# A change to a kernel

A Trainium2 kernel in Tile. Each change is traced through the code before it is run; then its result is given, and at the end why.

## The inputs

From the reference program:

~~~python
kernel_name = 'mk_hybrid_d1_jaxref_r8_591ad9'
~~~

The reference program's inputs, by name, type and shape:

~~~text
L0_attn_a_hidden_states: float32 [8, 512, 128]
L0_attn_a_ln_weight: float32 [128]
L0_attn_a_ln_bias: float32 [128]
L0_attn_a_k_weight: float32 [512, 128]
L0_attn_a_q_weight: float32 [512, 128]
L0_attn_a_bias: float32 [128]
L0_attn_b_w_qkv: float32 [384, 128]
L0_attn_b_w_out: float32 [128, 128]
L0_ffn_gate_w: float32 [128, 8]
L0_ffn_gate_b: float32 [8]
L0_ffn_w1: float32 [8, 128, 512]
L0_ffn_b1: float32 [8, 512]
L0_ffn_w2: float32 [8, 512, 128]
L0_ffn_b2: float32 [8, 128]
L0_ffn_ws1: float32 [128, 512]
L0_ffn_bs1: float32 [512]
L0_ffn_ws2: float32 [512, 128]
L0_ffn_bs2: float32 [128]
~~~

## The kernel

This version passes the check below.

~~~python
import math
from contextlib import ExitStack
import concourse.bass as bass
import concourse.tile as tile
from concourse import mybir
from concourse.masks import make_identity
from concourse._compat import with_exitstack
F32 = mybir.dt.float32
F32R = mybir.dt.float32r
BF16 = mybir.dt.bfloat16
I32 = mybir.dt.int32
AF = mybir.ActivationFunctionType
ALU = mybir.AluOpType
AX = mybir.AxisListType
PSUM = bass.MemoryType.PSUM
SP = mybir.EngineType.SP
PE = mybir.EngineType.PE
ACT = mybir.EngineType.Activation
DVE = mybir.EngineType.DVE
POOL = mybir.EngineType.Pool
P = 128
NB = 8
T = 4
S = P * T
NT = NB * T
TOK = NB * S
I = 512
IC = I // P
E = 8
HID = 512
HC = HID // P
NH = 16
HD = P // NH
RT = 256
NTILE = 2 * TOK // RT + E - 1
REG = TOK + RT
ROWS = E * REG + (E - 1) * RT
CX = P + 2
PR = RT * E // P
YROWS = 2 * TOK + 4 * P * PR
W_2 = HID
B_2 = W_2 + HID
B_1 = B_2 + P
NW = B_1 + HC
S_MAX = 1.0 - 1e-06
LN_EPS = 1e-05
LN2_EPS = 1e-12
THREE = ((0, 0), (0, 1), (1, 0))
@with_exitstack
def model_kernel(
    ctx: ExitStack,
    tc: tile.TileContext,
    hidden: bass.AP,
    ln_w: bass.AP,
    ln_b: bass.AP,
    k_w: bass.AP,
    q_w: bass.AP,
    a_bias: bass.AP,
    w_qkv: bass.AP,
    w_out: bass.AP,
    gate_w: bass.AP,
    gate_b: bass.AP,
    w1: bass.AP,
    b1: bass.AP,
    w2: bass.AP,
    b2: bass.AP,
    ws1: bass.AP,
    bs1: bass.AP,
    ws2: bass.AP,
    bs2: bass.AP,
    out: bass.AP,
):
    nc = tc.nc
    const = ctx.enter_context(tc.tile_pool(name="const", bufs=1))
    work = ctx.enter_context(tc.tile_pool(name="work", bufs=2))
    small = ctx.enter_context(tc.tile_pool(name="small", bufs=3))
    ps_mm = ctx.enter_context(tc.tile_pool(name="ps_mm", bufs=3, space=PSUM))
    ps_y = ctx.enter_context(tc.tile_pool(name="ps_y", bufs=2, space=PSUM))
    ps_tr = ctx.enter_context(tc.tile_pool(name="ps_tr", bufs=2, space=PSUM))
    ps_one = ctx.enter_context(tc.tile_pool(name="ps_one", bufs=1, space=PSUM))
    def fixed(shape, name, dt=F32):
        return const.tile(shape, dt, tag=name, name=name)
    pairs = [fixed([P, 2, T, P], f"x{g}") for g in range(NB // 2)]
    x = [pairs[b // 2][:, b % 2] for b in range(NB)]
    def load_x(b):
        nc.sync.dma_start(out=x[b], in_=hidden[b].rearrange("(p t) d -> p t d", t=T))
    load_x(0)
    kw = fixed([P, IC, P], "kw")
    nc.sync.dma_start(out=kw, in_=k_w.rearrange("(p c) d -> p c d", c=IC))
    load_x(1)
    lnw_bc = fixed([P, P], "lnw_bc")
    nc.sync.dma_start(out=lnw_bc, in_=ln_w.partition_broadcast(P))
    lnb_bc = fixed([P, P], "lnb_bc")
    nc.sync.dma_start(out=lnb_bc, in_=ln_b.partition_broadcast(P))
    bias_bc = fixed([P, P], "bias_bc")
    nc.sync.dma_start(out=bias_bc, in_=a_bias.partition_broadcast(P))
    qw = fixed([P, IC, P], "qw")
    nc.sync.dma_start(out=qw, in_=q_w.rearrange("(p c) d -> p c d", c=IC))
    for b in range(2, NB):
        load_x(b)
    gw_sb = fixed([P, E], "gw_sb")
    nc.sync.dma_start(out=gw_sb, in_=gate_w)
    gb_bc = fixed([P, E], "gb_bc")
    nc.sync.dma_start(out=gb_bc, in_=gate_b.partition_broadcast(P))
    b1_rows = fixed([(E + 1) * HC, P], "b1_rows")
    nc.sync.dma_start(out=b1_rows[: E * HC], in_=b1.rearrange("e (c p) -> (e c) p", p=P))
    nc.sync.dma_start(out=b1_rows[E * HC :], in_=bs1.rearrange("(c p) -> c p", p=P))
    ws1_sb = work.tile([P, HID], F32, tag="xn", name="ws1_sb")
    nc.sync.dma_start(out=ws1_sb, in_=ws1)
    ws2_sb = fixed([P, HC, P], "ws2_sb")
    nc.sync.dma_start(out=ws2_sb, in_=ws2.rearrange("(c p) d -> p c d", p=P))
    wr = fixed([P, E, NW], "wr")
    nc.sync.dma_start(out=wr[:, :, :W_2], in_=w1.rearrange("e d f -> d e f"))
    for e in range(E):
        nc.sync.dma_start(
            out=wr[:, e, W_2:B_2].rearrange("p (c d) -> p c d", c=HC),
            in_=w2[e].rearrange("(c p) d -> p c d", p=P),
        )
        nc.sync.dma_start(out=wr[:, e, B_2:B_1], in_=b2[e].partition_broadcast(P))
    bs2_bc = fixed([P, P], "bs2_bc")
    nc.sync.dma_start(out=bs2_bc, in_=bs2.partition_broadcast(P))
    wqkv_rows = fixed([P, 3, P], "wqkv_rows")
    nc.sync.dma_start(out=wqkv_rows, in_=w_qkv.rearrange("(j p) d -> p j d", p=P))
    wout_rows = fixed([P, P], "wout_rows")
    nc.sync.dma_start(out=wout_rows, in_=w_out)
    ident = fixed([P, P], "ident")
    make_identity(nc, ident)
    def constant(value, name, n=1):
        t = fixed([P, n], name)
        nc.gpsimd.memset(t, value)
        return t
    one = constant(1.0, "one")
    half = constant(-0.5, "half", 2 * T)
    zero = constant(0.0, "zero")
    scrap = fixed([P, 1], "scrap")
    alpha = (2.0 / math.pi) ** 1.125
    sq_bias = constant(alpha * math.pi / 4.0, "sq_bias")
    def within(t, first, last):
        for base, channel, pattern in (first, last):
            nc.gpsimd.affine_select(
                out=t, in_=t, compare_op=ALU.is_ge, fill=0.0, base=base,
                pattern=pattern, channel_multiplier=channel,
            )
    def numbers(shape, pattern, name, base=0, channel=0):
        t = fixed(shape, name)
        nc.gpsimd.iota(
            t, pattern=pattern, base=base, channel_multiplier=channel,
            allow_small_or_imprecise_dtypes=True,
        )
        return t
    before = fixed([P, P], "before", BF16)
    nc.gpsimd.memset(before, 1.0)
    nc.gpsimd.affine_select(
        out=before, in_=before, compare_op=ALU.is_ge, fill=0.0, base=-1,
        pattern=[[1, P]], channel_multiplier=-1,
    )
    ones = fixed([P, P], "ones", BF16)
    nc.gpsimd.memset(ones, 1.0)
    rank = numbers([P, E], [[-1, E]], "rank", base=E)
    expert = numbers([P, E], [[1, E]], "expert")
    region = numbers([P, E], [[REG, E]], "region")
    limits = numbers([P, TOK // RT], [[RT, TOK // RT]], "limits")
    tiles = numbers([P, NTILE], [[1, NTILE]], "tiles")
    tile_row = numbers([P, NTILE], [[RT, NTILE]], "tile_row")
    token2 = numbers([P, NB, T], [[2 * S, NB], [2, T]], "token2", channel=2 * T)
    upto = fixed([P, E, E], "upto")
    nc.gpsimd.memset(upto, 1.0)
    nc.gpsimd.affine_select(
        out=upto, in_=upto, compare_op=ALU.is_ge, fill=0.0, base=0,
        pattern=[[1, E], [-1, E]], channel_multiplier=0,
    )
    mask = fixed([P, NH, HD], "mask")
    nc.gpsimd.memset(mask, 1.0)
    within(mask, (0, 1, [[-HD, NH], [0, HD]]), (HD - 1, -1, [[HD, NH], [0, HD]]))
    own = fixed([P, E], "own")
    nc.gpsimd.memset(own, 1.0)
    within(own, (0, 1, [[-P // E, E]]), (P // E - 1, -1, [[P // E, E]]))
    row0 = numbers([P, 1], [[0, 1]], "row0", channel=PR)
    shift = fixed([P, E], "shift")
    nc.vector.tensor_scalar(shift, expert, float(REG - RT), None, op0=ALU.mult)
    nc.vector.tensor_mul(shift, shift, own)
    pad0 = fixed([P, 1], "pad0")
    nc.vector.tensor_reduce(pad0, shift, AX.X, ALU.add)
    nc.vector.tensor_add(pad0, pad0, row0)
    pad = fixed([P, PR, CX], "pad")
    nc.gpsimd.memset(pad, 0.0)
    to2 = numbers([P, PR], [[2, PR]], "to2", base=2 * (TOK + P * PR), channel=2 * PR)
    nc.vector.tensor_copy(pad[:, :, P], to2)
    xs = [nc.dram_tensor(f"xs{i}", [ROWS, CX], F32).ap() for i in range(2)]
    ys = [nc.dram_tensor(f"ys{i}", [YROWS, P], F32).ap() for i in range(2)]
    for i in range(2):
        nc.sync.dma_start(
            out=xs[i][E * REG :].rearrange("(p r) c -> p r c", r=PR),
            in_=pad[: (E - 1) * RT // PR],
        )
    nc.vector.tensor_scalar_add(pad[:, :, P], to2, float(-2 * P * PR))
    def transposes(sources, name):
        n = sources[0].shape[0]
        pt = ps_tr.tile([P, S], F32, tag="tr", name=f"tr_{name}")
        for j, src in enumerate(sources):
            nc.tensor.transpose(pt[:, j * P : j * P + n], src, ident[:n, :n])
        return pt[:, : (len(sources) - 1) * P + n]
    def parts(dst, src):
        nc.scalar.copy(dst[:, 0], src)
        nc.vector.tensor_sub(dst[:, 1], src, dst[:, 0].bitcast(F32))
    def inverse_root(r, src, floor=None):
        if floor is not None:
            nc.vector.tensor_scalar_max(r, src, floor)
            src = r
        nc.gpsimd.tensor_tensor(r, src, half[:, : r.shape[-1]], op=ALU.pow)
    def column(what, name, n=T):
        return small.tile([P, n], F32, tag=f"{what}{n}", name=f"{what}_{name}")
    def stats(srcs, name):
        n = len(srcs)
        st = small.tile([P, n, 6], F32, tag=f"bnst{n}", name=f"st_{name}")
        mv = small.tile([P, n, 2], F32, tag=f"mv{n}", name=f"mv_{name}")
        for i, src in enumerate(srcs):
            nc.vector.bn_stats(st[:, i], src)
        for i in range(n):
            nc.vector.bn_aggr(mv[:, i], st[:, i])
        return mv
    def inverse_std(mv, name):
        r = column("rstd", name, mv.shape[1])
        nc.vector.tensor_scalar_add(r, mv[:, :, 1], LN_EPS)
        inverse_root(r, r)
        return r
    def normalise(engine, dsts, srcs, mv, r):
        for i, (dst, src) in enumerate(zip(dsts, srcs)):
            engine.tensor_scalar(
                dst, src, mv[:, i, 0:1], r[:, i : i + 1], op0=ALU.subtract, op1=ALU.mult
            )
    def tokens(t, blocks):
        return [t[:, j, i] for j in range(len(blocks)) for i in range(T)]
    kT = fixed([P, IC, P], "kT")
    def keys():
        ksq = spool.tile([P, IC, P], F32, tag="sq", name="ksq", bufs=1)
        nc.scalar.activation(ksq, kw, AF.Square)
        kss = column("ss", "k")
        nc.vector.tensor_reduce(kss, ksq, AX.X, ALU.add)
        rk = column("rn", "k")
        inverse_root(rk, kss, 1e-24)
        yield
        for c in range(IC):
            nc.vector.tensor_scalar_mul(kw[:, c], kw[:, c], rk[:, c : c + 1])
        nc.vector.tensor_copy(
            kT.rearrange("p c i -> p (c i)"), transposes([kw[:, c] for c in range(IC)], "k")
        )
        yield
    def queries(g):
        n = 2 * T
        wide = [P, 2, T, P]
        name = f"q{g}"
        q = spool.tile(wide, F32, tag="q", name=f"q_{g}", bufs=2)
        nc.vector.tensor_sub(q, pairs[g], pairs[g][:, :, :, 0:1].to_broadcast(wide))
        rows = tokens(q, range(2))
        mv = stats(rows, name)
        r = column("rstd", name, n)
        nc.vector.tensor_scalar(
            r, mv[:, :, 1], LN2_EPS, LN2_EPS * LN_EPS, op0=ALU.mult, op1=ALU.add
        )
        nc.vector.tensor_add(r, r, mv[:, :, 1])
        inverse_root(r, r)
        nc.vector.tensor_add(
            pairs[g], pairs[g], bias_bc[:, None, None, :].to_broadcast(wide)
        )
        yield
        normalise(nc.gpsimd, rows, rows, mv, r)
        nc.gpsimd.tensor_mul(q, q, lnw_bc[:, None, None, :].to_broadcast(wide))
        nc.gpsimd.tensor_add(q, q, lnb_bc[:, None, None, :].to_broadcast(wide))
        yield
        sq = spool.tile([P, P], F32, tag="sq1", name=f"sqq_{g}", bufs=1)
        ss = column("ss", name, n)
        for i, row in enumerate(rows):
            nc.vector.scalar_tensor_tensor(
                sq, in0=row, scalar=1.0, in1=row, op0=ALU.mult, op1=ALU.mult,
                accum_out=ss[:, i : i + 1],
            )
        rq = column("rn", name, n)
        inverse_root(rq, ss, 1e-24)
        yield
        nc.vector.tensor_mul(
            q.rearrange("p j t d -> p (j t) d"), q.rearrange("p j t d -> p (j t) d"),
            rq[:, :, None].to_broadcast([P, n, P]),
        )
        qT = spool.tile([P, 2, S], F32, tag="qT", name=f"qT_{g}", bufs=1)
        for j in range(2):
            nc.scalar.copy(qT[:, j], transposes(rows[j * T : (j + 1) * T], f"q{g}_{j}"))
        yield
        for j in range(2):
            b = 2 * g + j
            us[b] = spool.tile([P, IC, S], F32, tag="u", name=f"u_{b}", bufs=3)
            for c in range(IC):
                s_ps = ps_mm.tile([P, S], F32, tag="mm", name=f"s_{b}_{c}")
                nc.tensor.matmul(s_ps, lhsT=kT[:, c], rhs=qT[:, j], start=True, stop=True)
                nc.vector.tensor_scalar(
                    us[b][:, c], s_ps, -S_MAX, S_MAX, op0=ALU.max, op1=ALU.min
                )
            yield
    us = {}
    def logs(b):
        v = spool.tile([P, IC, S], F32, tag="v", name=f"v_{b}", bufs=2)
        nc.scalar.activation(v, us[b], AF.Ln, bias=one, scale=1.0)
        nc.scalar.activation(us[b], us[b], AF.Ln, bias=one, scale=-1.0)
        return v
    def log_ratio(b, v):
        nc.vector.tensor_sub(us[b], v, us[b])
    def angle(b):
        nc.scalar.activation(us[b], us[b], AF.Tanh, scale=0.25)
        nc.scalar.activation(us[b], us[b], AF.Arctan)
    def power(b, v, i):
        if i == 0:
            nc.scalar.activation(v, us[b], AF.Square, bias=sq_bias, scale=alpha)
        elif i < 3:
            nc.scalar.activation(v, v, AF.Square)
        else:
            nc.vector.scalar_tensor_tensor(
                v, in0=us[b], scalar=math.pi / 4.0, in1=v, op0=ALU.add, op1=ALU.mult
            )
    def mixed(b, v):
        x_ps = ps_y.tile([P, T, P], F32, tag="y", name=f"xps_{b}")
        for t in range(T):
            for c in range(IC):
                nc.tensor.matmul(
                    x_ps[:, t], lhsT=v[:, c, t * P : (t + 1) * P], rhs=qw[:, c],
                    start=(c == 0), stop=(c == IC - 1),
                )
        yield
        sq = spool.tile([P, T, P], F32, tag="sq", name=f"sqx_{b}", bufs=1)
        nc.scalar.activation(sq, x_ps, AF.Square)
        yield
        ss = column("ss", f"x{b}")
        nc.vector.tensor_reduce(ss, sq, AX.X, ALU.add)
        rx = column("rn", f"x{b}")
        inverse_root(rx, ss, 1e-24)
        yield
        for t in range(T):
            nc.vector.scalar_tensor_tensor(
                x[b][:, t], in0=x_ps[:, t], scalar=rx[:, t : t + 1], in1=x[b][:, t],
                op0=ALU.mult, op1=ALU.add,
            )
        yield
    b1T = fixed([P, (E + 1) * HC], "b1T")
    wqkvT = fixed([P, 3, P], "wqkvT")
    woutT = fixed([P, P], "woutT")
    gw_hl = fixed([P, 2, E], "gw_hl", F32R)
    ws1_hl = fixed([P, 2, HID], "ws1_hl", F32R)
    def lay_out():
        parts(gw_hl, gw_sb)
        parts(ws1_hl, ws1_sb)
        nc.vector.tensor_copy(b1T, transposes([b1_rows], "b1"))
        nc.vector.tensor_copy(
            wr[:, :, B_1:], b1T[:, : E * HC].rearrange("p (e c) -> p e c", c=HC)
        )
        nc.gpsimd.tensor_add(
            wr[:, :, B_2:B_1], wr[:, :, B_2:B_1], bs2_bc[:, None, :].to_broadcast([P, E, P])
        )
        nc.scalar.copy(
            wqkvT.rearrange("p j d -> p (j d)"),
            transposes([wqkv_rows[:, j] for j in range(3)], "wqkv"),
        )
        nc.vector.tensor_copy(woutT, transposes([wout_rows], "wout"))
    mid = ctx.enter_context(tc.tile_pool(name="mid", bufs=2))
    tops = fixed([P, 2, NT], "tops")
    probs = fixed([P, 2, NT], "probs")
    count = fixed([P, E], "count", BF16)
    x_hl = {}
    def scatter(group, dst, rows, src):
        i = nc.gpsimd.indirect_dma_start(
            out=dst[:], out_offset=bass.IndirectOffsetOnAxis(ap=rows, axis=0),
            in_=src, in_offset=None,
        ).ins
        tc.declare_no_dep(i, group=group, reason="each row is written once")
        tc.add_to_no_dep_group(group, i)
    def dispatch(layer, g):
        name = f"{layer}_{g}"
        n = 2 * T
        if g == 0:
            nc.vector.memset(count, 0.0)
        srcs = tokens(pairs[g], range(2))
        mv = stats(srcs, name)
        r = inverse_std(mv, name)
        yield
        xn = mid.tile([P, n, CX], F32, tag="xn", name=f"xn_{name}", bufs=2)
        dsts = [xn[:, i, :P] for i in range(n)]
        normalise(nc.gpsimd, dsts, srcs, mv, r)
        nc.gpsimd.tensor_scalar(
            xn[:, :, P], token2[:, 2 * g : 2 * g + 2].rearrange("p j t -> p (j t)"),
            1.0, None, op0=ALU.mult,
        )
        yield
        for j in range(2):
            b = 2 * g + j
            x_hl[b] = mid.tile([P, 2, S], F32R, tag="hl", name=f"hl_{layer}_{b}", bufs=4)
            parts(x_hl[b], transposes(dsts[j * T : (j + 1) * T], f"{layer}_{b}"))
            yield
        full = [P, n, E]
        ps = ps_one.tile([P, 3, n * E], F32, tag="one", name=f"one_{name}")
        lg_ps = ps[:, :2].rearrange("p a n -> p (a n)").rearrange("p (t n) -> p t n", t=n)
        for t in range(n):
            for i in range(2):
                nc.tensor.matmul(
                    lg_ps[:, t],
                    lhsT=x_hl[2 * g + t // T][:, i, t % T * P : (t % T + 1) * P],
                    rhs=gw_hl.rearrange("p a e -> p (a e)"), start=(i == 0), stop=(i == 1),
                )
        yield
        lg = small.tile(full, F32, tag="lg", name=f"lg_{name}")
        nc.vector.tensor_add(lg, lg_ps[:, :, :E], gb_bc[:, None, :].to_broadcast(full))
        nc.vector.tensor_add(lg, lg, lg_ps[:, :, E:])
        oh = small.tile([P, 2, n, E], F32, tag="oh", name=f"oh_{name}")
        def first_largest(k):
            top = tops[:, k, g * n : (g + 1) * n]
            nc.vector.tensor_reduce(top, lg, AX.X, ALU.max)
            nc.vector.tensor_tensor(
                oh[:, k], lg, top[:, :, None].to_broadcast(full), ALU.is_equal
            )
            nc.vector.tensor_mul(oh[:, k], oh[:, k], rank[:, None, :].to_broadcast(full))
            best = column("best", f"{name}_{k}", n)
            nc.vector.tensor_reduce(best, oh[:, k], AX.X, ALU.max)
            nc.vector.tensor_tensor(
                oh[:, k], oh[:, k], best[:, :, None].to_broadcast(full), ALU.is_equal
            )
        first_largest(0)
        nc.vector.scalar_tensor_tensor(
            lg, in0=oh[:, 0], scalar=-3e38, in1=lg, op0=ALU.mult, op1=ALU.add
        )
        first_largest(1)
        both = small.tile(full, BF16, tag="both", name=f"both_{name}")
        nc.vector.tensor_add(both, oh[:, 0], oh[:, 1])
        pre = small.tile(full, BF16, tag="pre", name=f"pre_{name}")
        nc.vector.tensor_copy(pre[:, 0], count)
        for t in range(n - 1):
            nc.vector.tensor_add(pre[:, t + 1], pre[:, t], both[:, t])
        nc.vector.tensor_add(count, pre[:, n - 1], both[:, n - 1])
        place = ps[:, 2]
        nc.tensor.matmul(
            place, lhsT=before, rhs=both.rearrange("p t e -> p (t e)"), start=True, stop=False
        )
        nc.tensor.matmul(
            place, lhsT=ones, rhs=pre.rearrange("p t e -> p (t e)"), start=False, stop=True
        )
        first = small.tile(full, F32, tag="first", name=f"first_{name}")
        nc.vector.tensor_mul(first, oh[:, 0], expert[:, None, :].to_broadcast(full))
        nc.vector.tensor_reduce(xn[:, :, P + 1], first, AX.X, ALU.add)
        yield
        row = small.tile(full, F32, tag="row", name=f"row_{name}")
        nc.vector.tensor_add(
            row, place.rearrange("p (t e) -> p t e", t=n),
            region[:, None, :].to_broadcast(full),
        )
        sel = small.tile([P, 2, n, E], F32, tag="sel", name=f"sel_{name}")
        nc.vector.tensor_mul(sel, oh, row[:, None].to_broadcast([P, 2, n, E]))
        rows = small.tile([P, 2, n], I32, tag="rows", name=f"rows_{name}")
        with nc.allow_low_precision(reason="whole numbers, one of them not zero"):
            nc.vector.tensor_reduce(rows, sel, AX.X, ALU.add)
        yield
        for t in range(n):
            for k in range(2):
                scatter(f"to_experts{layer}", xs[layer], rows[:, k, t : t + 1], xn[:, t])
        yield
    def shared(layer, b):
        name = f"{layer}_{b}"
        hl = x_hl[b]
        hT = mid.tile([P, HC, S], F32, tag="hTs", name=f"hTs_{name}")
        for c in range(HC):
            h_ps = ps_mm.tile([P, S], F32, tag="mm", name=f"hs_{name}_{c}")
            for n, (i, j) in enumerate(THREE):
                nc.tensor.matmul(
                    h_ps, lhsT=ws1_hl[:, i, c * P : (c + 1) * P], rhs=hl[:, j],
                    start=(n == 0), stop=(n == 2),
                )
            i = E * HC + c
            nc.scalar.activation(hT[:, c], h_ps, AF.Gelu, bias=b1T[:, i : i + 1])
            yield
        y_ps = ps_y.tile([P, T, P], F32, tag="y", name=f"ysh_{name}")
        for t in range(T):
            for c in range(HC):
                nc.tensor.matmul(
                    y_ps[:, t], lhsT=hT[:, c, t * P : (t + 1) * P], rhs=ws2_sb[:, c],
                    start=(c == 0), stop=(c == HC - 1),
                )
            if t % 2:
                yield
        nc.vector.tensor_add(x[b], y_ps, x[b])
        yield
    def table(layer):
        def fresh(shape, what, dt=F32):
            return small.tile(shape, dt, tag=what, name=f"{what}_{layer}", bufs=1)
        c_ps = ps_one.tile([P, E], F32, tag="one", name=f"c_{layer}")
        nc.tensor.matmul(c_ps, lhsT=ones, rhs=count, start=True, stop=True)
        cnt = fresh([P, E], "cnt")
        nc.vector.tensor_copy(cnt, c_ps)
        pads = fresh([P, E], "pads")
        nc.vector.tensor_mul(pads, cnt, own)
        pad1 = fresh([P, 1], "pad1")
        nc.vector.tensor_reduce(pad1, pads, AX.X, ALU.add)
        pad_row = fresh([P, 1], "pad_row", I32)
        nc.vector.tensor_add(pad_row, pad1, pad0)
        scatter(f"to_experts{layer}", xs[layer], pad_row, pad.rearrange("p r c -> p (r c)"))
        M = TOK // RT
        over = fresh([P, E, M], "over")
        nc.vector.tensor_tensor(
            over, cnt[:, :, None].to_broadcast([P, E, M]),
            limits[:, None, :].to_broadcast([P, E, M]), ALU.is_gt,
        )
        nt = fresh([P, E], "nt")
        nc.vector.tensor_reduce(nt, over, AX.X, ALU.add)
        ends = fresh([P, E, E], "ends")
        nc.vector.tensor_mul(ends, upto, nt[:, None, :].to_broadcast([P, E, E]))
        end = fresh([P, E], "end")
        nc.vector.tensor_reduce(end, ends, AX.X, ALU.add)
        full = [P, NTILE, E]
        past = fresh(full, "past")
        nc.vector.tensor_tensor(
            past, tiles[:, :, None].to_broadcast(full), end[:, None, :].to_broadcast(full),
            ALU.is_ge,
        )
        of = fresh([P, NTILE], "of")
        nc.vector.tensor_reduce(of, past, AX.X, ALU.add)
        nc.vector.tensor_mul(past, past, nt[:, None, :].to_broadcast(full))
        begin = fresh([P, NTILE], "begin")
        nc.vector.tensor_reduce(begin, past, AX.X, ALU.add)
        where = fresh([P, 2, NTILE], "where", I32)
        nc.vector.tensor_scalar_min(where[:, 0], of, float(E - 1))
        r = fresh([P, NTILE], "r")
        nc.vector.scalar_tensor_tensor(
            r, in0=of, scalar=float(REG), in1=tile_row, op0=ALU.mult, op1=ALU.add
        )
        nc.vector.scalar_tensor_tensor(
            where[:, 1], in0=begin, scalar=float(-RT), in1=r, op0=ALU.mult, op1=ALU.add
        )
        return of, where
    def routed(layer, of, where, ring):
        def fetch(i):
            why = "computed on the chip, in range for any counts"
            r = nc.values_load(
                where[0:1, 1, i : i + 1], engines=[SP], min_val=0, max_val=ROWS - RT,
                skip_runtime_bounds_check_because=why,
            )
            e = nc.values_load(
                where[0:1, 0, i : i + 1], engines=[SP], min_val=0, max_val=E - 1,
                skip_runtime_bounds_check_because=why,
            )
            xt = ring.tile([P, 2, CX], F32, tag="xt", name=f"xt_{layer}_{i}", bufs=5)
            nc.sync.dma_start(
                out=xt, in_=xs[layer][bass.ds(r, RT)].rearrange("(p j) c -> p j c", j=2)
            )
            ws = ring.tile([P, NW], F32, tag="ws", name=f"ws_{layer}_{i}", bufs=5)
            nc.sync.dma_start(out=ws, in_=wr[:, bass.ds(e, 1)].rearrange("p a n -> p (a n)"))
            return xt, ws
        def output_part(i, j, xt, ws, hT, y_ps, y):
            for c in range(HC):
                nc.tensor.matmul(
                    y_ps[:, j], lhsT=hT[:, c, j * P : (j + 1) * P],
                    rhs=ws[:, W_2 + c * P : W_2 + (c + 1) * P],
                    start=(c == 0), stop=(c == HC - 1),
                )
        def send(i, j, ws, y_ps, y, to):
            nc.vector.tensor_add(y[:, j], y_ps[:, j], ws[:, B_2:B_1])
            scatter(f"to_tokens{layer}", ys[layer], to[:, j : j + 1], y[:, j])
        def hidden_part(i, m, w_hl, hl):
            h_ps = ps_mm.tile([P, 2, RT], F32, tag="mm", name=f"h_{layer}_{i}_{m}")
            for q in range(2):
                c = 2 * m + q
                for n, (a, v) in enumerate(THREE):
                    nc.tensor.matmul(
                        h_ps[:, q], lhsT=w_hl[:, a, c * P : (c + 1) * P], rhs=hl[:, v],
                        start=(n == 0), stop=(n == 2),
                    )
            return h_ps
        def gelu(i, m, h_ps, ws, hT):
            for q in range(2):
                c = 2 * m + q
                nc.scalar.activation(hT[:, c], h_ps[:, q], AF.Gelu, bias=ws[:, B_1 + c : B_1 + c + 1])
        AHEAD = 3
        fetched = {i: fetch(i) for i in range(AHEAD)}
        w_hl, t_hl, hT = {}, {}, {}
        def split(i):
            w_hl[i] = ring.tile([P, 2, HID], F32R, tag="w_hl", name=f"w_hl_{layer}_{i}")
            parts(w_hl[i], fetched[i][1][:, :W_2])
        def turned(i):
            xt = fetched[i][0]
            return transposes([xt[:, j, :P] for j in range(2)], f"t{layer}_{i}")
        def turn(i, pt):
            t_hl[i] = ring.tile([P, 2, RT], F32R, tag="t_hl", name=f"t_hl_{layer}_{i}")
            parts(t_hl[i], pt)
        with tc.manual_schedule(engines={PE, ACT, DVE}):
            turn(0, turned(0))
            split(0)
            for i in range(NTILE + 1):
                p = i - 1
                if i + AHEAD < NTILE:
                    fetched[i + AHEAD] = fetch(i + AHEAD)
                if i < NTILE:
                    hT[i] = ring.tile([P, HC, RT], F32, tag="hT", name=f"hT_{layer}_{i}")
                    h0 = hidden_part(i, 0, w_hl[i], t_hl[i])
                if i + 1 < NTILE:
                    pt = turned(i + 1)
                if p >= 0:
                    xt, ws = fetched[p]
                    y_ps = ps_y.tile([P, 2, P], F32, tag="y", name=f"y_{layer}_{p}")
                    y = ring.tile([P, 2, P], F32, tag="yo", name=f"yo_{layer}_{p}", bufs=3)
                    to = ring.tile([P, 2], I32, tag="to", name=f"to_{layer}_{p}", bufs=3)
                    output_part(p, 0, xt, ws, hT[p], y_ps, y)
                if i < NTILE:
                    h1 = hidden_part(i, 1, w_hl[i], t_hl[i])
                if p >= 0:
                    output_part(p, 1, xt, ws, hT[p], y_ps, y)
                if i < NTILE:
                    gelu(i, 0, h0, fetched[i][1], hT[i])
                if p >= 0:
                    nc.vector.scalar_tensor_tensor(
                        to, in0=xt[:, :, P + 1], scalar=of[:, p : p + 1], in1=xt[:, :, P],
                        op0=ALU.not_equal, op1=ALU.add,
                    )
                if i + 1 < NTILE:
                    turn(i + 1, pt)
                    split(i + 1)
                if p >= 0:
                    send(p, 0, ws, y_ps, y, to)
                if i < NTILE:
                    gelu(i, 1, h1, fetched[i][1], hT[i])
                if p >= 0:
                    send(p, 1, ws, y_ps, y, to)
    def softmax():
        nc.vector.tensor_sub(probs[:, 1], tops[:, 1], tops[:, 0])
        nc.scalar.activation(probs[:, 1], probs[:, 1], AF.Exp)
        nc.vector.tensor_scalar_add(probs[:, 0], probs[:, 1], 1.0)
        nc.vector.reciprocal(probs[:, 0], probs[:, 0])
        nc.vector.tensor_mul(probs[:, 1], probs[:, 1], probs[:, 0])
    def fetch_y(layer, b, pool):
        y = pool.tile([P, T, 2, P], F32, tag="y2", name=f"y2_{layer}_{b}", bufs=3)
        nc.sync.dma_start(
            out=y,
            in_=ys[layer][2 * S * b : 2 * S * (b + 1)].rearrange(
                "(p t k) d -> p t k d", t=T, k=2
            ),
        )
        return y
    def combine(layer, b, y):
        for t in range(T):
            i = b * T + t
            for k in range(2):
                nc.vector.scalar_tensor_tensor(
                    x[b][:, t], in0=y[:, t, k], scalar=probs[:, k, i : i + 1], in1=x[b][:, t],
                    op0=ALU.mult, op1=ALU.add,
                )
    mask2 = mask.rearrange("p h e -> p (h e)")
    def feature_map(pool, dst, src, name):
        shape = list(src.shape)
        e = pool.tile(shape, F32, tag=f"e{name[0]}", name=f"e_{name}")
        nc.scalar.activation(e, src, AF.Exp)
        r = pool.tile(shape, F32, tag=f"r{name[0]}", name=f"r_{name}")
        nc.scalar.activation(r, src, AF.Relu)
        nc.vector.scalar_tensor_tensor(
            dst, in0=e, scalar=1.0, in1=r, op0=ALU.min, op1=ALU.add
        )
    def linear_attention(b, pool):
        srcs = [x[b][:, t] for t in range(T)]
        mv = stats(srcs, f"c{b}")
        r = inverse_std(mv, f"c{b}")
        yield
        xn = pool.tile([P, T, P], F32, tag="xn3", name=f"xn3_{b}")
        dsts = [xn[:, t] for t in range(T)]
        normalise(nc.gpsimd, dsts, srcs, mv, r)
        yield
        xnT = pool.tile([P, S], F32, tag="xnT", name=f"xnT_{b}")
        nc.scalar.copy(xnT, transposes(dsts, f"c{b}"))
        yield
        q_ps = ps_mm.tile([P, S], F32, tag="mm", name=f"q_ps_{b}")
        nc.tensor.matmul(q_ps, lhsT=wqkvT[:, 0], rhs=xnT, start=True, stop=True)
        qf = pool.tile([P, S], F32, tag="qf", name=f"qf_{b}")
        feature_map(pool, qf, q_ps, f"q_{b}")
        yield
        kf = pool.tile([P, T, P], F32, tag="kf", name=f"kf_{b}")
        vv = pool.tile([P, T, P + 1], F32, tag="vv", name=f"vv_{b}")
        nc.gpsimd.memset(vv[:, :, P : P + 1], 1.0)
        for m in range(T // 2):
            kv_ps = ps_mm.tile([P, 2, 2 * P], F32, tag="mm", name=f"kv_ps_{b}_{m}")
            for r in range(2):
                t = 2 * m + r
                nc.tensor.matmul(
                    kv_ps[:, r], lhsT=xnT[:, t * P : (t + 1) * P],
                    rhs=wqkvT[:, 1:3].rearrange("p j d -> p (j d)"), start=True, stop=True,
                )
            feature_map(pool, kf[:, 2 * m : 2 * m + 2], kv_ps[:, :, :P], f"k_{b}_{m}")
            nc.scalar.copy(vv[:, 2 * m : 2 * m + 2, :P], kv_ps[:, :, P:])
            yield
        m_ps = ps_one.tile([P, P + 1], F32, tag="one", name=f"m_ps_{b}")
        for t in range(T):
            nc.tensor.matmul(
                m_ps, lhsT=kf[:, t], rhs=vv[:, t], start=(t == 0), stop=(t == T - 1)
            )
        kvx = pool.tile([P, P + NH], F32, tag="kvx", name=f"kvx_{b}")
        nc.vector.tensor_mul(kvx[:, :P], m_ps[:, :P], mask2)
        ksum = small.tile([P, 1], F32, tag="ksum", name=f"ksum_{b}")
        nc.vector.tensor_copy(ksum, m_ps[:, P : P + 1])
        nc.vector.tensor_scalar_mul(kvx[:, P:], mask[:, :, 0], ksum)
        yield
        ao = pool.tile([P, T, P], F32, tag="ao", name=f"ao_{b}")
        for m in range(T // 2):
            n_ps = ps_y.tile([P, 2, 2 * P], F32, tag="y", name=f"n_ps_{b}_{m}")
            for r in range(2):
                t = 2 * m + r
                nc.tensor.matmul(
                    n_ps[:, r, : P + NH], lhsT=qf[:, t * P : (t + 1) * P], rhs=kvx,
                    start=True, stop=True,
                )
            den = small.tile([P, 2, NH], F32, tag="den", name=f"den_{b}_{m}")
            nc.vector.tensor_scalar_max(den, n_ps[:, :, P : P + NH], 1e-06)
            nc.vector.reciprocal(den, den)
            for r in range(2):
                nc.vector.tensor_mul(
                    ao[:, 2 * m + r].rearrange("p (h e) -> p h e", e=HD),
                    n_ps[:, r, :P].rearrange("p (h e) -> p h e", e=HD),
                    den[:, r, :, None].to_broadcast([P, NH, HD]),
                )
        yield
        aoT = pool.tile([P, S], F32, tag="aoT", name=f"aoT_{b}")
        nc.scalar.copy(aoT, transposes([ao[:, t] for t in range(T)], f"ao_{b}"))
        yield
        y_ps = ps_y.tile([P, T, P], F32, tag="y", name=f"yc_{b}")
        for t in range(T):
            nc.tensor.matmul(
                y_ps[:, t], lhsT=aoT[:, t * P : (t + 1) * P], rhs=woutT, start=True, stop=True
            )
        nc.vector.tensor_add(x[b], y_ps, x[b])
        yield
    def step(gen, n=1):
        for _ in range(n):
            next(gen, None)
    G = NB // 2
    with tc.tile_pool(name="spool", bufs=3) as spool, tc.manual_schedule(engines={PE, ACT, DVE}):
        k, q = keys(), queries(0)
        step(q)
        step(k)
        step(q)
        step(k)
        step(q, 4)
        lay_out()
        d, sh = None, []
        for g in range(G):
            a, b = 2 * g, 2 * g + 1
            va = logs(a)
            if d:
                step(d, 4)
            log_ratio(a, va)
            vb = logs(b)
            if d:
                step(d, 2)
            for s in sh:
                step(s, 2)
            log_ratio(b, vb)
            nc.scalar.activation(scrap, zero, AF.Arctan)
            angle(a)
            q = queries(g + 1) if g + 1 < G else iter(())
            step(q)
            power(a, va, 0)
            power(a, va, 1)
            power(a, va, 2)
            step(q)
            if d:
                step(d)
            power(a, va, 3)
            ma, mb = mixed(a, va), mixed(b, vb)
            step(ma)
            angle(b)
            step(q)
            power(b, vb, 0)
            step(ma)
            power(b, vb, 1)
            step(q)
            power(b, vb, 2)
            step(ma)
            step(q, 2)
            step(ma)
            power(b, vb, 3)
            step(mb)
            sh = [shared(0, 2 * g - 2), shared(0, 2 * g - 1)] if g else []
            for s in sh:
                step(s, 4)
            for s in sh:
                step(s)
            step(mb, 3)
            for s in sh:
                step(s)
            if d:
                step(d)
            d = dispatch(0, g)
            step(d)
        step(d, 8)
        for s in sh:
            step(s, 2)
        where = table(0)
        for b in range(NB - 2, NB):
            s = shared(0, b)
            step(s, 8)
    with tc.tile_pool(name="ring0", bufs=2) as ring:
        routed(0, *where, ring)
    with tc.tile_pool(name="apool", bufs=2) as apool, tc.manual_schedule(engines={PE, ACT, DVE}):
        softmax()
        ys2 = [fetch_y(0, b, apool) for b in range(2)]
        la = []
        for b in range(2):
            combine(0, b, ys2[b])
            la.append(linear_attention(b, apool))
            step(la[b], 3)
        d, sh = iter(()), [iter(())] * 2
        for g in range(G):
            A, B = la
            step(A, 3)
            step(d)
            step(B, 3)
            for s in sh:
                step(s, 3)
            step(A)
            step(d, 2)
            step(B)
            step(d)
            step(A)
            sh = [shared(1, b) for b in (2 * g - 4, 2 * g - 3)] if g >= 2 else [iter(())] * 2
            step(d)
            step(B)
            step(sh[0], 2)
            step(d)
            step(A)
            step(sh[0], 2)
            step(B)
            if g + 1 < G:
                ys2 = [fetch_y(0, b, apool) for b in (2 * g + 2, 2 * g + 3)]
            step(A)
            step(B)
            step(sh[1], 2)
            if g + 1 < G:
                for j in range(2):
                    b = 2 * g + 2 + j
                    combine(0, b, ys2[j])
                    la[j] = linear_attention(b, apool)
                    step(la[j])
                for j in range(2):
                    step(la[j], 2)
            step(sh[1], 2)
            step(d)
            d = dispatch(1, g)
            step(d)
        for s in sh:
            step(s, 4)
        step(d, 8)
        where = table(1)
        for b in range(NB - 4, NB):
            s = shared(1, b)
            step(s, 8)
    with tc.tile_pool(name="ring1", bufs=2) as ring:
        routed(1, *where, ring)
    with tc.tile_pool(name="opool", bufs=2) as opool:
        softmax()
        for b in range(NB):
            combine(1, b, fetch_y(1, b, opool))
            nc.sync.dma_start(out=out[b].rearrange("(p t) d -> p t d", t=T), in_=x[b])
_INS = [
    "L0_attn_a_hidden_states",
    "L0_attn_a_ln_weight",
    "L0_attn_a_ln_bias",
    "L0_attn_a_k_weight",
    "L0_attn_a_q_weight",
    "L0_attn_a_bias",
    "L0_attn_b_w_qkv",
    "L0_attn_b_w_out",
    "L0_ffn_gate_w",
    "L0_ffn_gate_b",
    "L0_ffn_w1",
    "L0_ffn_b1",
    "L0_ffn_w2",
    "L0_ffn_b2",
    "L0_ffn_ws1",
    "L0_ffn_bs1",
    "L0_ffn_ws2",
    "L0_ffn_bs2",
]
_OUTS = [((8, 512, 128), "float32")]
def kernel(**inputs):
    import numpy as _np
    import concourse.bacc as _bacc
    import concourse.tile as _tile
    from concourse import mybir as _mybir
    from concourse.bass_utils import run_bass_kernel_spmd as _run
    nc = _bacc.Bacc("TRN2", target_bir_lowering=False, num_devices=1)
    arrays, args = {}, []
    for name in _INS:
        a = _np.ascontiguousarray(inputs[name])
        arrays[f"in_{name}_dram"] = a
        args.append(
            nc.dram_tensor(
                f"in_{name}_dram", a.shape, _mybir.dt.from_np(a.dtype), kind="ExternalInput"
            ).ap()
        )
    for i, (shape, dtype) in enumerate(_OUTS):
        dt = _mybir.dt.from_np(_np.dtype(dtype))
        args.append(nc.dram_tensor(f"out_{i}_dram", shape, dt, kind="ExternalOutput").ap())
    with _tile.TileContext(nc) as tc:
        model_kernel(tc, *args)
    r = _run(nc, [arrays], core_ids=[0])
    return r.results[0]["out_0_dram"]
~~~

## The check

Each version is built for the chip and then run in the instruction-level simulator with its race detector on. The run must end, and the outputs must be finite and agree with the reference within bounds. A version can fail by a data race, a semaphore race, a deadlock, NaN or inf, wrong values, a read of memory that it has not written, or a refusal by the build. The simulator fills memory that was never written with NaN and refuses most reads of bytes that still belong to an earlier tile. Tile gives a tile its slot at its first write; tiles of one tag take their slots in the order in which the code first writes them, while other ready work may be reordered; a deadlock over slots is found when the kernel is built.

## Change 1, to the kernel above

~~~diff
--- before.py
+++ after.py
@@ -158,7 +158,9 @@
     nc.gpsimd.memset(ones, 1.0)
     rank = numbers([P, E], [[-1, E]], "rank", base=E)
     expert = numbers([P, E], [[1, E]], "expert")
-    region = numbers([P, E], [[REG, E]], "region")
+    region = fixed([P, E], "region", BF16)
+    nc.gpsimd.memset(region, 0.0)
+    nc.vector.tensor_scalar(region[:1], expert[:1], float(REG), None, op0=ALU.mult)
     limits = numbers([P, TOK // RT], [[RT, TOK // RT]], "limits")
     tiles = numbers([P, NTILE], [[1, NTILE]], "tiles")
     tile_row = numbers([P, NTILE], [[RT, NTILE]], "tile_row")
@@ -260,11 +262,8 @@
         )
         nc.vector.tensor_add(r, r, mv[:, :, 1])
         inverse_root(r, r)
-        nc.vector.tensor_add(
-            pairs[g], pairs[g], bias_bc[:, None, None, :].to_broadcast(wide)
-        )
-        yield
-        normalise(nc.gpsimd, rows, rows, mv, r)
+        yield
+        normalise(nc.vector, rows, rows, mv, r)
         nc.gpsimd.tensor_mul(q, q, lnw_bc[:, None, None, :].to_broadcast(wide))
         nc.gpsimd.tensor_add(q, q, lnb_bc[:, None, None, :].to_broadcast(wide))
         yield
@@ -277,6 +276,9 @@
             )
         rq = column("rn", name, n)
         inverse_root(rq, ss, 1e-24)
+        nc.gpsimd.tensor_add(
+            pairs[g], pairs[g], bias_bc[:, None, None, :].to_broadcast(wide)
+        )
         yield
         nc.vector.tensor_mul(
             q.rearrange("p j t d -> p (j t) d"), q.rearrange("p j t d -> p (j t) d"),
@@ -382,7 +384,7 @@
         yield
         xn = mid.tile([P, n, CX], F32, tag="xn", name=f"xn_{name}", bufs=2)
         dsts = [xn[:, i, :P] for i in range(n)]
-        normalise(nc.gpsimd, dsts, srcs, mv, r)
+        normalise(nc.vector, dsts, srcs, mv, r)
         nc.gpsimd.tensor_scalar(
             xn[:, :, P], token2[:, 2 * g : 2 * g + 2].rearrange("p j t -> p (j t)"),
             1.0, None, op0=ALU.mult,
@@ -394,19 +396,19 @@
             parts(x_hl[b], transposes(dsts[j * T : (j + 1) * T], f"{layer}_{b}"))
             yield
         full = [P, n, E]
-        ps = ps_one.tile([P, 3, n * E], F32, tag="one", name=f"one_{name}")
-        lg_ps = ps[:, :2].rearrange("p a n -> p (a n)").rearrange("p (t n) -> p t n", t=n)
+        flat = "p t e -> p (t e)"
+        ps = ps_one.tile([P, 2, n, E], F32, tag="one", name=f"one_{name}")
+        lg_ps, place = ps[:, 0], ps[:, 1]
         for t in range(n):
-            for i in range(2):
+            hl = x_hl[2 * g + t // T]
+            for i, (a, v) in enumerate(THREE):
                 nc.tensor.matmul(
-                    lg_ps[:, t],
-                    lhsT=x_hl[2 * g + t // T][:, i, t % T * P : (t % T + 1) * P],
-                    rhs=gw_hl.rearrange("p a e -> p (a e)"), start=(i == 0), stop=(i == 1),
+                    lg_ps[:, t], lhsT=hl[:, v, t % T * P : (t % T + 1) * P], rhs=gw_hl[:, a],
+                    start=(i == 0), stop=(i == 2),
                 )
         yield
         lg = small.tile(full, F32, tag="lg", name=f"lg_{name}")
-        nc.vector.tensor_add(lg, lg_ps[:, :, :E], gb_bc[:, None, :].to_broadcast(full))
-        nc.vector.tensor_add(lg, lg, lg_ps[:, :, E:])
+        nc.vector.tensor_add(lg, lg_ps, gb_bc[:, None, :].to_broadcast(full))
         oh = small.tile([P, 2, n, E], F32, tag="oh", name=f"oh_{name}")
         def first_largest(k):
             top = tops[:, k, g * n : (g + 1) * n]
@@ -420,36 +422,36 @@
             nc.vector.tensor_tensor(
                 oh[:, k], oh[:, k], best[:, :, None].to_broadcast(full), ALU.is_equal
             )
-        first_largest(0)
+            return best
+        best = first_largest(0)
         nc.vector.scalar_tensor_tensor(
             lg, in0=oh[:, 0], scalar=-3e38, in1=lg, op0=ALU.mult, op1=ALU.add
         )
         first_largest(1)
         both = small.tile(full, BF16, tag="both", name=f"both_{name}")
         nc.vector.tensor_add(both, oh[:, 0], oh[:, 1])
-        pre = small.tile(full, BF16, tag="pre", name=f"pre_{name}")
-        nc.vector.tensor_copy(pre[:, 0], count)
-        for t in range(n - 1):
-            nc.vector.tensor_add(pre[:, t + 1], pre[:, t], both[:, t])
-        nc.vector.tensor_add(count, pre[:, n - 1], both[:, n - 1])
-        place = ps[:, 2]
+        nc.vector.tensor_scalar(
+            xn[:, :, P + 1], best, -1.0, float(E), op0=ALU.mult, op1=ALU.add
+        )
+        yield
         nc.tensor.matmul(
-            place, lhsT=before, rhs=both.rearrange("p t e -> p (t e)"), start=True, stop=False
-        )
-        nc.tensor.matmul(
-            place, lhsT=ones, rhs=pre.rearrange("p t e -> p (t e)"), start=False, stop=True
-        )
-        first = small.tile(full, F32, tag="first", name=f"first_{name}")
-        nc.vector.tensor_mul(first, oh[:, 0], expert[:, None, :].to_broadcast(full))
-        nc.vector.tensor_reduce(xn[:, :, P + 1], first, AX.X, ALU.add)
-        yield
-        row = small.tile(full, F32, tag="row", name=f"row_{name}")
-        nc.vector.tensor_add(
-            row, place.rearrange("p (t e) -> p t e", t=n),
-            region[:, None, :].to_broadcast(full),
-        )
+            place.rearrange(flat), lhsT=before, rhs=both.rearrange(flat), start=True, stop=False
+        )
+        for t in range(1, n):
+            nc.tensor.matmul(
+                place[:, t:].rearrange(flat), lhsT=ones, rhs=both[:, : n - t].rearrange(flat),
+                start=False, stop=False,
+            )
+        for last, t in ((False, region), (True, count)):
+            nc.tensor.matmul(
+                place, lhsT=ones, rhs=t[:, None, :].to_broadcast(full), start=False, stop=last
+            )
+        added = small.tile([P, E], F32, tag="added", name=f"added_{name}")
+        nc.vector.tensor_reduce(added, both.rearrange("p t e -> p e t"), AX.X, ALU.add)
+        nc.vector.tensor_add(count, count, added)
+        yield
         sel = small.tile([P, 2, n, E], F32, tag="sel", name=f"sel_{name}")
-        nc.vector.tensor_mul(sel, oh, row[:, None].to_broadcast([P, 2, n, E]))
+        nc.vector.tensor_mul(sel, oh, place[:, None].to_broadcast([P, 2, n, E]))
         rows = small.tile([P, 2, n], I32, tag="rows", name=f"rows_{name}")
         with nc.allow_low_precision(reason="whole numbers, one of them not zero"):
             nc.vector.tensor_reduce(rows, sel, AX.X, ALU.add)
@@ -662,7 +664,7 @@
         yield
         xn = pool.tile([P, T, P], F32, tag="xn3", name=f"xn3_{b}")
         dsts = [xn[:, t] for t in range(T)]
-        normalise(nc.gpsimd, dsts, srcs, mv, r)
+        normalise(nc.vector, dsts, srcs, mv, r)
         yield
         xnT = pool.tile([P, S], F32, tag="xnT", name=f"xnT_{b}")
         nc.scalar.copy(xnT, transposes(dsts, f"c{b}"))
~~~

### Trace

**Step 1. The hunks in order.**
- `region` becomes BF16 [128, 8], zeroed by GpSimd, with row 0 written by VectorE.
- `queries`: the bias add into `pairs[g]` moves to a later phase and to GpSimd. `normalise` moves to VectorE.
- `dispatch`: `normalise` moves to VectorE.
- Logits: `ps` becomes [128, 2, 8, 8] in tag "one", with three F32R matmuls per token tile.
- `first_largest` now returns `best`, and `xn[:, :, P + 1]` is computed from it.
- `pre`, `first` and `row` go. Place is built wholly on PE, `count` is updated through `added`, and the yields are rearranged.
- `linear_attention`: `normalise` moves to VectorE.

**Step 2. Is `region` exact in BF16?** REG = 4096 + 256 = 4352 = 17·256. The largest value is 7·17·256, and 119 fits in eight significant bits. Row 0 alone is non-zero, so `lhsT=ones` sums the column to 4352·e on every partition. `expert` is written by the iota before `region[:1]` is computed, and the memset covers rows 1 to 127. The value is sound.

**Step 3. `queries`.** Could the bias add now land after a use of x that needs it? It sits in phase 3 of the generator. The first later writer of x[b] is the last phase of `mixed`, traced after the generator has gone past that point: for g = 0, six steps run before the loop. The earlier reader is `nc.vector.tensor_sub(q, pairs[g], ...)`, traced before the add, so Tile orders the write after that read. The yield count in this generator is unchanged: one removed, one added around `normalise`.

**Step 4. VectorE `normalise`.** Operands are SBUF F32 with two F32 [P, 1] scalars, so the shared scalar dtype is respected. All start at partition 0. `r` comes from the GpSimd power, traced before. Nothing is wrong here.

**Step 5. Logits in PSUM.** `ps` takes 2·64·4 = 512 bytes of one 2 KiB bank. For t = 0 the three matmuls open and close a group in columns 0 to 7. t = 1 uses `start` again, which clears the bank's bits but not its data; t = 7 likewise. Each group is finished before the next starts, so nothing accumulates wrongly. The dropped low-by-low product is far below the kept terms.

**Step 6. `best` and the first expert.** `rank` is 8 − e, so the maximum after the mask is 8 − e for the first winner, and −1·best + 8 = e. The tag "best8" has three slots and two are used per dispatch. The value read belongs to k = 0, whose tile is still live. This agrees with the old `first`.

**Step 7. Place.** `before` gives the rank inside a token tile. The loop for t = 1 adds `both[:, :7]` to tiles 1 to 7, t = 4 adds `both[:, :4]` to tiles 4 to 7, and t = 7 adds tile 0 to tile 7. Their sum is the exclusive prefix. `region` and the old `count` follow, the last with stop=True. `count` holds at most 32 per partition, exact in BF16, and its update follows the matmul that reads it. The `start` clears bits only, and the logits were already read. `sel` takes one PSUM operand, within the rule the Trainium skill's PSUM page gives for VectorE.

**Step 8. How many yields has `dispatch` now?** Old: statistics 1, `normalise` 2, the j loop 3 and 4, logits 5, `first` 6, `rows` 7, scatter 8. New: 1, 2, 3, 4, logits 5, after `xn[:, :, P + 1]` 6, after `count` 7, after `rows` 8, scatter 9. Two yields are added and one removed. The scatter loop therefore runs on the ninth `next`, where it ran on the eighth before.

**Step 9. Does layer 0 make nine calls?** One follows creation. The next trip has `step(d, 4)`, `step(d, 2)`, `step(d)` after the third power and `step(d)` before the replacement: 1 + 4 + 2 + 1 + 1 = 9. The last generator gets 1 plus `step(d, 8)` = 9. All four pairs scatter.

**Step 10. Does layer 1?** One call follows creation. In the next trip: `step(d)` makes 2, `step(d, 2)` makes 4, then `step(d)` after B 5, after `sh =` 6, after `step(sh[0], 2)` 7, and the one after the last `step(sh[1], 2)` 8. Then `d = dispatch(1, g)` replaces it. So the generators for g = 0, 1 and 2 stop at the yield after `rows`. Their lines `scatter(f"to_experts{layer}", xs[layer], rows[:, k, t : t + 1], xn[:, t])` are never traced. Only g = 3 gets 1 + 8 = 9.

**Step 11. What follows from the missing scatters?** `count` was updated for all four pairs at call 7, and g = 3 places its rows after those reserved for the others. `table(1)` sizes tiles from the full counts. Three quarters of the assigned rows of `xs[1]` were never written: the pad scatter fills only rows after each expert's count, and the initial DMA only the tail from E·REG. In `routed(1)`, `fetch(0)` loads `xs[layer][bass.ds(r, RT)]` with r at an expert's region start, which is g = 0 territory unless that expert drew nothing there. The loaded rows are the NaN fill.

**Step 12. Where does it surface?** NaN enters `xt`, its transposes, the hidden matmuls and GELU. `to` would also be formed from NaN columns P and P + 1, so the scatter rows to `ys[1]` would become meaningless, and token rows of groups 0 to 2 would never be properly written. `combine(1, ...)` would read more fill.

**Step 13. Slots of tag "one".** The `dispatch` tile is now held from call 5 to call 8. `m_ps` of A and B is written before call 5 in the trip, and none comes before call 8. The longer hold closes no cycle.

**Step 14. Weighing.** The arithmetic and the new operands hold, and the build has no visible reason to refuse. The lost layer 1 scatters are certain on every schedule, being a Python trace matter. The forecast is NaN from the unwritten rows of `xs[1]`, met at the first expert tiles of the second routed pass. The same event could be named as a read of unwritten memory, or as an out-of-range scatter index; since the fill is NaN, the NaN label ranks first.

Verdict before the run: it produces NaN or inf (chance of passing: 4 in 100).

### Result

The version produced NaN or inf.

~~~text
NonfiniteError: xs1 has 33280 nan elements, 100%
~~~

## Trying a fix

Steps 10 and 11 found this: 33280 = RT·CX = 256·130, one whole fetch from `xs1`, all NaN. Layer 1 must supply a ninth `next` before `d = dispatch(1, g)`. Extending the last `step(d)` there keeps the changed phases and leaves layer 0's nine calls alone.

~~~diff
--- before.py
+++ after.py
@@ -843,5 +843,5 @@
                     step(la[j], 2)
             step(sh[1], 2)
-            step(d)
+            step(d, 2)
             d = dispatch(1, g)
             step(d)
~~~

Groups 0 to 2 now get 1 + 1 + 2 + 1 + 1 + 1 + 2 = 9 calls, so all four pairs scatter before `table(1)`. The `ps` tile is still last read at call 8, before the next trip's `m_ps`, so tag "one" closes no cycle. No tile or byte is added. The remaining risk is a value fault hidden until now, such as a near-tie in the three-product logits; it looks small. Chance of passing: 90 in 100.

The patched version passed the check.

The pass confirms that the ninth call closes the fault and that no value fault showed behind it; the patched version was not run on a chip. The patch cures: it adds only the missing call and gives up no part of the change. "Layer 1 must supply a ninth `next`" is too strong: one yield fewer in `dispatch`, for instance the one after the `xn[:, :, P + 1]` write, would let eight calls suffice, though that was not run.

## Why change 1 failed

The rule comes from the code: `step` runs a generator only as far as its counted calls reach, and rebinding `d` drops the rest with no error, since nothing in the code checks that the generator has finished. The default in `next(gen, None)` only makes surplus calls harmless. The passing kernel had the same eight calls in layer 1, but its scatters ran on call eight.

A chip would be harmed too (not run): the rows are missing from the program, so it would read leftover DRAM, also as destination rows.

The trace in hindsight. Steps 8 to 11 decided it. Recounted, these hold: 1 + 4 + 2 + 1 + 1 = 9 and 1 + 8 = 9 for the last pair in layer 0. Also recounted: 7 · 4352 = 30464 = 119 · 256, and 512 bytes for `ps`.

The result settles the label left open in step 14: the check reported NaN in `xs1` itself. The meaningless `to` rows and later reads in step 12 were not observed. The patched version passed with the arithmetic left alone, which supports steps 2 to 7 and the slot argument of step 13 without testing any hunk alone.

To carry over. When a change adds or removes a `yield` in a generator driven by counted `step` calls, recount the calls at every place that drives it, above all where the variable is rebound: rebinding drops the work that was never reached without a message.
